# A change to a kernel

A Trainium2 kernel in raw Bass. Each change is traced through the code before it is run; then its result is given, and at the end why.

## The inputs

From the reference program:

~~~python
kernel_name = 'mk_xattn_seq_d4_seqx_r8_bd4a74'
~~~

The reference program's inputs, by name, type and shape:

~~~text
x: float32 [4, 256, 128]
ctx_1024: float32 [4, 256, 128]
mask_Bx1x1xS2_if1: int32 [4, 1, 1, 256]
mask_1x1xSxS2_ik0: int32 [1, 1, 256, 256]
mask_BxS2_ik0: int32 [4, 256]
L0_xattn_Wq1: float32 [16, 128, 8]
L0_xattn_Wk1: float32 [16, 128, 8]
L0_xattn_Wv1: float32 [16, 128, 8]
L0_xattn_Wq2: float32 [16, 128, 8]
L0_xattn_Wk2: float32 [16, 128, 8]
L0_xattn_Wv2: float32 [16, 128, 8]
L0_xattn_ln1_g: float32 [128]
L0_xattn_ln1_b: float32 [128]
L0_xattn_ln2_g: float32 [128]
L0_xattn_ln2_b: float32 [128]
L0_xattn_ln3_g: float32 [128]
L0_xattn_ln3_b: float32 [128]
L0_xattn_fc1_w: float32 [128, 128]
L0_xattn_fc1_b: float32 [128]
L0_xattn_fc2_w: float32 [128, 128]
L0_xattn_fc2_b: float32 [128]
L1_xattn_ln_g: float32 [128]
L1_xattn_ln_b: float32 [128]
L1_xattn_wq: float32 [128, 1024]
L1_xattn_bq: float32 [1024]
L1_xattn_wkv: float32 [128, 2048]
L1_xattn_bkv: float32 [2048]
L1_xattn_wo: float32 [1024, 128]
L1_xattn_bo: float32 [128]
L2_xattn_Wq1: float32 [128, 128]
L2_xattn_bq1: float32 [128]
L2_xattn_Wk1: float32 [128, 128]
L2_xattn_bk1: float32 [128]
L2_xattn_Wv1: float32 [128, 128]
L2_xattn_bv1: float32 [128]
L2_xattn_Wo1: float32 [128, 128]
L2_xattn_bo1: float32 [128]
L2_xattn_Wq2: float32 [128, 128]
L2_xattn_bq2: float32 [128]
L2_xattn_Wk2: float32 [128, 128]
L2_xattn_bk2: float32 [128]
L2_xattn_Wv2: float32 [128, 128]
L2_xattn_bv2: float32 [128]
L2_xattn_Wo2: float32 [128, 128]
L2_xattn_bo2: float32 [128]
L2_xattn_Wf1: float32 [512, 128]
L2_xattn_bf1: float32 [512]
L2_xattn_Wf2: float32 [128, 512]
L2_xattn_bf2: float32 [128]
L2_xattn_g1: float32 [128]
L2_xattn_be1: float32 [128]
L2_xattn_g2: float32 [128]
L2_xattn_be2: float32 [128]
L2_xattn_g3: float32 [128]
L2_xattn_be3: float32 [128]
L3_xattn_edge_fea: float32 [1]
L3_xattn_wq: float32 [128, 128]
L3_xattn_bq: float32 [128]
L3_xattn_wk: float32 [128, 128]
L3_xattn_bk: float32 [128]
L3_xattn_wv: float32 [128, 128]
L3_xattn_bv: float32 [128]
L3_xattn_gamma: float32 [128]
L3_xattn_beta: float32 [128]
~~~

## The kernel

This version passes the check below. Parts that the changes do not touch are left out, as marked.

~~~python
from contextlib import ExitStack
import numpy as np
import concourse.bass as bass
from concourse import mybir
F32 = mybir.dt.float32
BF16 = mybir.dt.bfloat16
I32 = mybir.dt.int32
ALU = mybir.AluOpType
ACT = mybir.ActivationFunctionType
AX = mybir.AxisListType
P = 128
B, S, D, H = 4, 256, 128, 16
DK = D // H
HS = 64
T = S // P
EPS = 1e-5
NEG = -(2.0 ** 126)
CAP = 2.0 ** 125
PAD = float(-2 ** 32 + 1)
PARTS = 3
# ... lines 21 to 24 left out
RING = 3
L0S, L0C, L1, L2S, L2C, L3 = range(6)
LAYERS = [L0S, L0C, L1, L2S, L2C, L3]
STEPS = [(layer, b) for layer in LAYERS for b in range(B)]
N = len(STEPS)
CAUSAL = (L0S, L1)
UNITS = 8
WEIGHTS = [("L0.q1", 128), ("L0.k1", 128), ("L0.v1", 128), ("L0.q2", 128), ("L0.k2", 128), ("L0.v2", 128),
           ("L0.fc1", 128), ("L0.fc2", 128), ("L1.q", 1024), ("L1.k", 1024), ("L1.v", 1024), ("L1.o", 1024),
           ("L2.q1", 128), ("L2.k1", 128), ("L2.v1", 128), ("L2.o1", 128),
           ("L2.q2", 128), ("L2.k2", 128), ("L2.v2", 128), ("L2.o2", 128), ("L2.f1", 512), ("L2.f2", 512),
# ... lines 36 to 46 stand in the diff
    for name, n in table:
        found[name] = (at, at + n)
# ... lines 49 to 61 left out
R_AT, R_N = offsets(ROWS)
# ... lines 63 to 67 left out
def narrow(n):
    return 0 <= n < N and STEPS[n][0] != L1
def wide(n):
    return 0 <= n < N and STEPS[n][0] == L1
# ... lines 72 to 110 stand in the diff
            if narrow(k + 1):
                plan.append(("s", k + 1, u))
            plan += pieces_at(k, u)
            if 0 <= k < N:
# ... lines 115 to 121 stand in the diff
def score_banks(n, v):
    g, t = divmod(v, T)
    if STEPS[n][0] in CAUSAL and t == 0:
        return [(t, 4 * g, 4, P)]
# ... lines 126 to 136 stand in the diff
    with ExitStack() as stack:
# ... lines 138 to 141 left out
        def sem(name):
            return stack.enter_context(nc.semaphore(name))
        w_sb = sb("w_sb", [P, RESIDENT + P])
        row_sb = sb("row_sb", [P, R_N])
# ... lines 146 to 153 left out
        v_sb = [sb(f"v_sb{b}", [P, T, H, 32]) for b in range(B)]
# ... lines 155 to 161 left out
        negmax = [sb(f"negmax{i}", [P, T, H]) for i in range(2)]
        nm_rest = sb("nm_rest", [P, T, 8])
        nm_parts = [sb(f"nm_parts{i}", [P, T, PARTS, 8], BF16) for i in range(2)]
        nm_rows = [sb(f"nm_rows{i}", [PARTS * 8, S], BF16) for i in range(2)]
        nm1 = sb("nm1", [P, T, 2])
        nm1_rest = sb("nm1_rest", [P, T, 2])
# ... lines 168 to 173 left out
        src_rows = sb("src_rows", [H, B, S], BF16)
        zero_row = sb("zero_row", [H, S], BF16)
        pad_row = sb("pad_row", [H, S], BF16)
        tgt_bias = sb("tgt_bias", [P, T, S], BF16)
        tgt_bias_t = sb("tgt_bias_t", [P, T, S], BF16)
        raw = [t[:, :, :].rearrange("p t n -> p (t n)") for t in v1_sb]
        int_tgt = raw[0][:, 0:4 * S].bitcast(I32).rearrange("p (w t k) -> p w t k", w=2, t=T)
        int_src = raw[0][0:H, 4 * S:8 * S].bitcast(I32).rearrange("p (b k) -> p b k", b=B)
        int_key = raw[1][:, 0:S].bitcast(I32)
        key_f = raw[1][:, S:2 * S]
        const_f = raw[1][:, 2 * S:2 * S + K_N - K_F32]
        key_min = sb("key_min", [P, 1])
        q_gate = sb("q_gate", [P, 1])
        q_gate_bias = sb("q_gate_bias", [P, 1])
        o_sb = sb("o_sb", [P, 4, S])
        res = [[sb(f"res{b}_{i}", [P, T, D]) for i in range(2)] for b in range(B)]
        ctx_sb = [sb(f"ctx_sb{b}", [P, T, D]) for b in range(B)]
        x_turned = [sb(f"x_turned{b}", [P, S]) for b in range(B)]
        ctx_turned = [sb(f"ctx_turned{b}", [P, S]) for b in range(B)]
        ctxm_turned = [sb(f"ctxm_turned{b}", [P, S]) for b in range(B)]
        kvn_turned = [sb(f"kvn_turned{b}", [P, S]) for b in range(B)]
        z_sb = sb("z_sb", [P, T, D])
        z_turned = sb("z_turned", [P, S])
        y_sb = sb("y_sb", [P, T, D])
        xh_sb = sb("xh_sb", [P, T, D])
        kvn_sb = sb("kvn_sb", [P, T, D])
# ... lines 200 to 203 left out
        mean_var = sb("mean_var", [P, T, 2])
        var_eps = sb("var_eps", [P, T])
        rstd = sb("rstd", [P, T])
        minus_half = sb("minus_half", [P, T])
        absmax = sb("absmax", [P, T])
        live0 = [sb(f"live0_{b}", [P, T]) for b in range(B)]
        live1 = [sb(f"live1_{b}", [P, T]) for b in range(B)]
# ... lines 211 to 213 left out
        m_ps = psum("m_ps", [P, 512])
        m_bf = m_ps[:, :].bitcast(BF16)
        small_loaded = sem("small_loaded")
        rows_loaded = sem("rows_loaded")
        ctx_t_loaded = sem("ctx_t_loaded")
# ... lines 219 to 224 stand in the diff
        dve_step = sem("dve_step")
        pool_step = sem("pool_step")
        stack_blank = [sem(f"stack_blank{i}") for i in range(RING)]
        v_blank = sem("v_blank")
        blank = sem("blank")
        consts_ready = sem("consts_ready")
        masks_ready = sem("masks_ready")
        work_full = sem("work_full")
        work_free = sem("work_free")
        s_full = sem("s_full")
        s_free = sem("s_free")
        st_full = sem("st_full")
        exp_done = sem("exp_done")
        pv_done = sem("pv_done")
# ... lines 239 to 242 left out
        stacked = [sem(f"stacked{i}") for i in range(RING)]
        key_row_ready = sem("key_row_ready")
        nm_parts_ready = sem("nm_parts_ready")
        nm_stacked = [sem(f"nm_stacked{i}") for i in range(2)]
        nm1_parts_ready = sem("nm1_parts_ready")
        x_ready = sem("x_ready")
        kv_ready = sem("kv_ready")
        y_ready = sem("y_ready")
        var_ready = sem("var_ready")
        rstd_ready = sem("rstd_ready")
        result_ready = sem("result_ready")
        stored = sem("stored")
        bounce = [nc.dram_tensor(f"bounce{i}", [2, PARTS, P, S], BF16, kind="Internal").ap() for i in range(2)]
# ... lines 256 to 258 left out
        def R(name, a=0, n=None):
            lo, hi = R_AT[name]
            return row_sb[:, lo + a:(hi if n is None else lo + a + n)]
        def R2(name):
            return R(name).unsqueeze(1).to_broadcast([P, T, D])
        def C(name, i=0):
            lo = C_AT[name][0] + i
            return col_sb[:, lo:lo + 1]
# ... lines 267 to 269 left out
            return const_bf[:, K_AT[name][0] - K_BF:K_AT[name][1] - K_BF]
# ... lines 271 to 282 stand in the diff
            sp.dma_start(x_turned[0][:, :], x_t[:, 0:S]).then_inc(x0_loaded, 16)
            sp.dma_start(w_sb[:, W_CUTS[0]:W_CUTS[1]], weights[:, W_CUTS[0]:W_CUTS[1]]).then_inc(w_loaded[0], 16)
            sp.dma_start(const_sb[:, :], consts[:, 0:K_F32]).then_inc(small_loaded, 16)
            sp.dma_start(const_f, consts[:, K_F32:K_N]).then_inc(small_loaded, 16)
            sp.dma_start(col_sb[:, :], cols).then_inc(small_loaded, 16)
            def blank_stack(i):
                for t in (q_stack[i], k_stack[i]):
                    rows_ = t[PARTS * PARTS * DK:ALL_ROWS, :, :].rearrange("p h q -> p (h q)").bitcast(F32)
                    sp.dma_start(rows_, fixed_rows).then_inc(stack_blank[i], 16)
            blank_stack(0)
            for b in range(1, B):
# ... lines 294 to 314 stand in the diff
                    sp.wait_ge(pv_done, UNITS * NARROW[j - RING] + UNITS)
                sp.wait_ge(bounced[j % 2], 16 * (j // 2 + 1))
                src = bounce[j % 2]
                for a in range(PARTS):
                    part = src[0, a].rearrange("(d h) q -> d (h q)", h=H)
                    sp.dma_start(q_stack[slot][24 * a:24 * a + 24, :, :].rearrange("p h q -> p (h q)"),
                                 part.unsqueeze(0).to_broadcast([PARTS, DK, H * S])).then_inc(stacked[slot], 16)
                every = src[1].rearrange("a (d h) q -> (a d) (h q)", h=H)
                sp.dma_start(k_stack[slot][0:72, :, :].rearrange("p h q -> p (h q)"),
                             every.unsqueeze(0).to_broadcast([PARTS, PARTS * DK, H * S])).then_inc(stacked[slot], 16)
                sp.dma_start(k_stack[slot][MASK_ROW:MASK_ROW + 1, :, :], row).then_inc(stacked[slot], 16)
            blank_stack(1)
            blank_stack(2)
            def late_weights(x):
                for name in LATE[x]:
# ... lines 330 to 336 stand in the diff
                        late_weights("first")
                    elif n == step_of(L2S, 0):
                        sp.wait_ge(work_full, WORK[("v", 2 * B - 1, 0)] + 1)
# ... lines 340 to 353 left out
        def _(pool):
            steps = [0]
            def then(ins):
                steps[0] += 1
                ins.then_inc(pool_step, 1)
                pool.wait_ge(pool_step, steps[0])
# ... lines 360 to 365 left out
            then(nc.gpsimd.memset(ones[:, :], 1.0))
# ... lines 367 to 393 stand in the diff
                return nc.tensor.matmul(o, lhs, rhs, start=start, stop=True, skip_group_check=True)
# ... lines 395 to 397 left out
            def bias(o, rhs):
# ... lines 399 to 401 left out
            def scores(n, v):
# ... lines 403 to 405 left out
                if v == 0:
# ... lines 407 to 413 stand in the diff
                    if i >= 2:
                        pe.wait_ge(s_free, i - 1)
# ... lines 416 to 521 left out
            def piece(kind, n, u):
# ... lines 523 to 574 left out
                if kind == "out":
# ... lines 576 to 585 left out
                    for t in range(T):
                        last = mm(m_ps[:, t * P:(t + 1) * P], z_turned[:, t * P:(t + 1) * P],
# ... lines 588 to 594 stand in the diff
                    if layer == L0S:
                        for t in range(T):
# ... lines 597 to 603 stand in the diff
                if kind == "ff1":
# ... lines 605 to 624 left out
                if kind.startswith("v1_"):
                    t, half = divmod(int(kind[-1]), 2)
# ... lines 627 to 629 left out
                raise ValueError(kind)
# ... lines 631 to 636 stand in the diff
                    times_v(n, u)
# ... lines 638 to 648 left out
        def _(act):
            def full(kind, n, u=0):
                act.wait_ge(work_full, WORK[(kind, n, u)] + 1)
            def biased(o, i, c):
                return nc.scalar.activation(o, i, ACT.Identity, bias=c, scale=1.0)
            act.wait_ge(small_loaded, 48)
            for kind, n, u in PLAN:
# ... lines 656 to 675 left out
                elif kind == "qk":
# ... lines 677 to 684 left out
                    if layer in (L0S, L0C):
                        both = m_ps[:, :].rearrange("p (w q) -> p w q", w=2)
                        nc.scalar.activation(first, both, ACT.Copy)
                        nc.scalar.activation(q[:, :, :], both, ACT.Copy).then_inc(work_free, 1)
# ... lines 689 to 695 stand in the diff
                                                     bias=q_gate_bias[:, :], scale=q_gate[:, :])
                            else:
                                biased(o[:, 0, :], m_ps[:, 0:S], C(bq))
                            ins = biased(o[:, 1, :], m_ps[:, S:2 * S], C(bk))
# ... lines 700 to 711 left out
                elif kind == "qk1":
# ... lines 713 to 718 left out
                    for e in range(2):
                        half = slice(HS * e, HS * e + HS)
                        lo = C_AT["L1.bq"][0] + u
# ... lines 722 to 730 stand in the diff
                        nc.scalar.activation(ctxm_turned[b][:, :], m_ps[:, S:2 * S], ACT.Copy)
                    nc.scalar.activation(x_turned[b][:, :], m_ps[:, 0:S], ACT.Copy).then_inc(work_free, 1)
# ... lines 733 to 746 left out
        def _(dve):
            steps = [0]
            def then(ins):
                steps[0] += 1
                ins.then_inc(dve_step, 1)
                dve.wait_ge(dve_step, steps[0])
            def full(kind, n, u=0):
                dve.wait_ge(work_full, WORK[(kind, n, u)] + 1)
            v = nc.vector
# ... lines 756 to 791 stand in the diff
                if sem_of is None:
                    then(ins)
                else:
                    ins.then_inc(sem_of, 1)
# ... lines 796 to 827 stand in the diff
                        i = SBANK[("s1", n, u, x)]
# ... lines 829 to 835 left out
                        dve.wait_ge(blank, 1)
# ... lines 837 to 843 stand in the diff
                    then(v.reciprocal(rec1[:, :], o_ps[:, S:2 * S]))
# ... lines 845 to 854 stand in the diff
                        v.tensor_scalar(q0_own[:, :], K("own_head"), q[:, 0, 0:1], None, ALU.mult).then_inc(q0_ready, 1)
# ... lines 856 to 858 left out
                elif kind == "count":
# ... lines 860 to 864 left out
                    dve.wait_ge(work_free, after_use(kind, n))
                    then(v.tensor_reduce(length[:, :], nonzero[:, :], AX.X, ALU.add))
# ... lines 867 to 887 stand in the diff
                    if kind == "v1_0" and b >= 2:
                        dve.wait_ge(pv_done, UNITS * (n - 2) + UNITS)
                    v.tensor_tensor(v1_sb[b % 2][:, t, half * 512:half * 512 + 512], m_ps[:, :],
                                    R("L1.bv", half * 512, 512), ALU.add).then_inc(work_free, 1)
                elif kind in ("turn0", "turn1"):
# ... lines 893 to 896 left out
                    if t == 0 and layer in (L2S, L2C) and Z_TURNS[n] > 1:
                        last = [m for m in Z_TURNS if m < n][-1]
# ... lines 899 to 978 stand in the diff
    c[:, slice(*K_AT["ident"])] = np.eye(P)
# ... lines 980 to 993 left out
def kernel(**inputs):
# ... lines 995 to 1003 left out
    def l2(name):
        return a[f"L2_xattn_{name}"]
    def l3(name):
        return a[f"L3_xattn_{name}"]
# ... lines 1008 to 1011 left out
    for i in "12":
# ... lines 1013 to 1016 left out
        w[f"L2.k{i}"] = by_depth(l2(f"Wk{i}").T)
# ... lines 1018 to 1025 stand in the diff
        r[f"L2.g{i}"], r[f"L2.be{i}"] = l2(f"g{i}"), l2(f"be{i}")
    def depth_col(v):
        return v.reshape(H, DK).T.reshape(P, 1)
# ... lines 1029 to 1035 stand in the diff
        "weights": np.concatenate([w[name] for name, _ in WEIGHTS], axis=1),
        "rows": np.concatenate([r[name] for name, _ in ROWS]).reshape(1, R_N),
# ... lines 1038 to 1050 left out
~~~

## The check

Each version is built for the chip and then run in the instruction-level simulator with its race detector on. The run must end, and the outputs must be finite and agree with the reference within bounds. A version can fail by a data race, a semaphore race, a deadlock, NaN or inf, wrong values, a read of memory that it has not written, or a refusal by the build. The simulator fills memory that was never written with NaN and refuses most reads of bytes that still belong to an earlier tile.

## Change 1, to the kernel above

~~~diff
--- before.py
+++ after.py
@@ -36,11 +36,10 @@
            ("L3.q", 128), ("L3.k", 128), ("L3.v", 128)]
 ROWS = [("L0.g1", 128), ("L0.b1", 128), ("L0.g2", 128), ("L0.b2", 128), ("L0.g3", 128), ("L0.b3", 128),
         ("L0.fc2b", 128), ("L1.g", 128), ("L1.b", 128), ("L1.bv", 1024), ("L1.bo", 128),
-        ("L2.bv1", 128), ("L2.bo1", 128), ("L2.g1", 128), ("L2.be1", 128),
-        ("L2.bv2", 128), ("L2.bo2", 128), ("L2.g2", 128), ("L2.be2", 128),
+        ("L2.bo1", 128), ("L2.g1", 128), ("L2.be1", 128), ("L2.bo2", 128), ("L2.g2", 128), ("L2.be2", 128),
         ("L2.bf2", 128), ("L2.g3", 128), ("L2.be3", 128), ("L3.bv", 128), ("L3.g", 128), ("L3.b", 128)]
 COLS = [("L0.fc1b", 1), ("L1.bq", 8), ("L1.bk", 8), ("L2.bq1", 1), ("L2.bk1", 1), ("L2.bq2", 1), ("L2.bk2", 1),
-        ("L2.bf1", 4), ("L3.bq", 1), ("L3.bk", 1)]
+        ("L2.bf1", 4), ("L2.bv1", 1), ("L2.bv2", 1), ("L3.bq", 1), ("L3.bk", 1)]
 CONSTS = [("own_head", 16), ("key", 256), ("ident", 128), ("causal", 128), ("causalT", 128), ("pick", 256)]
 def offsets(table):
     at, found = 0, {}
@@ -72,39 +71,49 @@
 NARROW = [n for n in range(N) if narrow(n)]
 ORD = {n: j for j, n in enumerate(NARROW)}
 TAILS = {
-    L0S: [("turn0", 0), ("turn1", 0.5), ("x_turn", 4), ("kv_turn", 6)],
-    L0C: [("turn0", 0), ("turn1", 0.5), ("x_turn", 3), ("ff1", 4), ("ff2", 5), ("y_turn", 9)],
+    L0S: [("turn0", 0), ("turn1", 1.5), ("sum", 2), ("norm", 3), ("live", 4.5), ("x_turn", 6)],
+    L0C: [("turn0", 0), ("turn1", 1.5), ("sum", 2), ("norm", 3), ("x_turn", 4), ("ff1", 5.5), ("ff2", 6.5),
+          ("norm2", 7.5), ("again", 8.5), ("norm3", 9.5), ("y_turn", 10)],
     L1: [("out", 0), ("x_turn", 1)],
-    L2S: [("turn0", 0), ("turn1", 0.5), ("z_turn", 1.5), ("out", 2.5), ("x_turn", 5)],
-    L2C: [("turn0", 0), ("turn1", 0.5), ("z_turn", 1.5), ("out", 2.5), ("x_turn", 5), ("ff1a", 5.5), ("ff1b", 6),
-          ("ff2", 7), ("y_turn", 9)],
-    L3: [("turn0", 0), ("turn1", 0.5)],
+    L2S: [("turn0", 0), ("turn1", 1.5), ("z_turn", 2), ("out", 3), ("norm", 4), ("x_turn", 5.5)],
+    L2C: [("turn0", 0), ("turn1", 1.5), ("z_turn", 2), ("out", 3), ("norm", 4), ("x_turn", 5.5),
+          ("ff1a", 6), ("ff1b", 6.5), ("ff2", 7.5), ("norm2", 8.5), ("y_turn", 9.5)],
+    L3: [("turn0", 0), ("turn1", 1.5), ("sum", 2), ("norm", 3)],
 }
-BEFORE_WIDE = [("turn0", 0), ("turn1", 0.5), ("x_turn", 2), ("ff1", 3), ("ff2", 4), ("y_turn", 5)]
+BEFORE_WIDE = [("turn0", 0), ("turn1", 1), ("sum", 2), ("norm", 2.5), ("x_turn", 3), ("ff1", 3.5), ("ff2", 4),
+               ("norm2", 4.5), ("again", 5), ("norm3", 5.5), ("y_turn", 6)]
+NO_BANK = ("st", "pv", "s", "s1", "sum", "norm", "live", "norm2", "again", "norm3", "split", "kv_sum", "kv_norm",
+           "masks")
 def pieces_at(k, at):
     got = []
+    for n, half, p in ((k, 1, 1), (k + 1, 0, 5)):
+        if narrow(n) and p == at:
+            got.append(("nm", n, half))
     for n, place in ((k - 2, at + UNITS), (k - 1, at)):
         if 0 <= n < N:
             tail = BEFORE_WIDE if STEPS[n] == (L0C, B - 1) else TAILS[STEPS[n][0]]
             got += [(name, n, 0) for name, p in tail if p == place]
     if narrow(k + 2):
         counted = STEPS[k + 2][0] in (L0S, L0C)
-        got += [(name, k + 2, 0) for name, p in (("qk", 2), ("count", 3), ("v", 3.5))
+        got += [(name, k + 2, 0) for name, p in (("qk", 2.5), ("split", 3.5), ("count", 4.5), ("v", 5.5))
                 if p == at and (name != "count" or counted)]
+    if wide(k + 2):
+        places = (3.5, 4.5, 5.5) if narrow(k) else (6.5, 7, 7.5)
+        got += [(name, k + 2, 0) for name, p in zip(("kv_sum", "kv_norm", "kv_turn"), places) if p == at]
     if wide(k + 1):
         got += [(f"v1_{i}", k + 1, 0) for i, p in enumerate((1, 3, 5, 7)) if p == at]
-    for n, half, p in ((k + 1, 0, 5), (k, 1, 1)):
-        if narrow(n) and p == at:
-            got.append(("nm", n, half))
+    if k == B - 1 and at in MASKS_AT:
+        got.append(("masks", k, MASKS_AT.index(at)))
     return got
+MASKS_AT = (0.5, 5.5, 6.5, 7.5)
 def make_plan():
     plan = []
     for k in range(-2, N + 2):
         for u in range(UNITS):
             i = UNITS * k + u
-            for name, ahead in (("qk1", 3), ("s1", 2)):
+            for name, ahead in (("s1", 2), ("qk1", 3)):
                 n, p = divmod(i + ahead, UNITS)
-                if i >= 0 and wide(n):
+                if wide(n):
                     plan.append((name, n, p))
             if 0 <= i + 1 < UNITS * N:
                 plan.append(("st", *divmod(i + 1, UNITS)))
@@ -115,7 +124,7 @@
                 plan.append(("pv", k, u))
             plan += pieces_at(k, u + 0.5)
             n, p = divmod(i + 2, UNITS)
-            if i >= 0 and wide(n):
+            if wide(n):
                 plan.append(("nm1", n, p))
     return plan
 PLAN = make_plan()
@@ -126,11 +135,15 @@
     return [(t, 4 * g + 2 * x, 2, S) for x in range(2)]
 def number(events):
     return {e: i for i, e in enumerate(events)}
-WORK = number([e for e in PLAN if e[0] not in ("st", "pv", "s", "s1")])
+WORK = number([e for e in PLAN if e[0] not in NO_BANK])
 SBANK = number([(kind, n, v, x) for kind, n, v in PLAN if kind in ("s", "s1")
                 for x in range(len(score_banks(n, v)) if kind == "s" else 2)])
 def after_use(kind, n, u=0):
     return WORK[(kind, n, u)] + 1
+NORMS = number([e for e in PLAN if e[0] in ("sum", "again", "kv_sum", "ff2") or e[0] == "out" and narrow(e[1])])
+ADDED = {("y_turn", L0C): (1, "L1.bo"), ("x_turn", L1): (0, "L2.bo1"), ("x_turn", L2S): (1, "L2.bo2"),
+         ("x_turn", L2C): (0, "L2.bf2"), ("y_turn", L2C): (1, "L3.bv")}
+ADDS = number([(kind, STEPS[n]) for kind, n, _ in PLAN if 0 <= n < N and (kind, STEPS[n][0]) in ADDED])
 OUSE = number([(n, h) for n in range(N) for h in range(UNITS if wide(n) else 2)])
 def attention_stack_program(nc, x, x_t, ctx, ctx_t, weights, rows, cols, consts, fixed_rows, src_mask, tgt_mask, tgt_mask_t,
                             key_mask, out):
@@ -219,6 +232,8 @@
         x0_loaded = sem("x0_loaded")
         x_loaded = sem("x_loaded")
         tok_loaded = sem("tok_loaded")
+        ctx_loaded = sem("ctx_loaded")
+        bias_added = sem("bias_added")
         w_loaded = [sem(f"w_loaded{i}") for i in range(len(W_CUTS) - 1)]
         late_loaded = {x: sem(f"late_loaded_{x}") for x in LATE}
         masks_loaded = sem("masks_loaded")
@@ -271,12 +286,17 @@
         def by_head(ap, heads):
             return ap.unsqueeze(1).to_broadcast([ap.shape[0], heads, ap.shape[1]])
         def has(name):
-            return {n: i + 1 for i, n in enumerate(n for n in range(N) if (name, n, 0) in WORK)}
-        X_TURNS, Y_TURNS, Z_TURNS = has("x_turn"), has("y_turn"), has("z_turn")
-        KV_TURNS, COUNTS = has("kv_turn"), has("count")
+            return {n: i + 1 for i, n in enumerate(n for n in NARROW if (name, n, 0) in WORK)}
+        X_TURNS, Y_TURNS, Z_TURNS, COUNTS = has("x_turn"), has("y_turn"), has("z_turn"), has("count")
         def step_of(layer, b):
             return STEPS.index((layer, b))
         STARTS_IN = {L0S: 0, L0C: 1, L1: 1, L2S: 0, L2C: 1, L3: 1}
+        def split(engine, then_, src, rest_, p):
+            then_(engine.tensor_scalar(src, src, CAP, None, ALU.min))
+            then_(engine.tensor_copy(p(0), src))
+            then_(engine.tensor_tensor(rest_, src, p(0), ALU.subtract))
+            then_(engine.tensor_copy(p(1), rest_))
+            return engine.tensor_tensor(p(2), rest_, p(1), ALU.subtract)
         block = stack.enter_context(nc.Block())
         @block.sync
         def _(sp):
@@ -294,21 +314,22 @@
                 sp.dma_start(x_turned[b][:, :], x_t[:, b * S:(b + 1) * S]).then_inc(x_loaded, 16)
             for b in range(B):
                 sp.dma_start(res[b][0][:, :, :], x[b].rearrange("(t p) d -> p t d", p=P)).then_inc(tok_loaded, 16)
-                sp.dma_start(ctx_sb[b][:, :, :], ctx[b].rearrange("(t p) d -> p t d", p=P)).then_inc(tok_loaded, 16)
-            def stack_step(n):
-                j, layer, b = ORD[n], *STEPS[n]
-                slot = j % RING
+            def store_parts(n):
+                j = ORD[n]
                 sp.wait_ge(parts_ready, j + 1)
                 if j >= 2:
                     sp.wait_ge(stacked[(j - 2) % RING], 16 * 5 * ((j - 2) // RING + 1))
                 sp.dma_start(bounce[j % 2].rearrange("w a p q -> p (w a) q"),
                              parts[j % 2][:, :, :, :].rearrange("p w a q -> p (w a) q")).then_inc(bounced[j % 2], 16)
+            def stack_step(n):
+                j, layer, b = ORD[n], *STEPS[n]
+                slot = j % RING
                 if layer in (L0S, L0C):
                     sp.wait_ge(key_row_ready, COUNTS[n])
                     row = key_row[b][:, :]
                 else:
                     if j == ORD[step_of(L2S, 0)]:
-                        sp.wait_ge(masks_ready, 1)
+                        sp.wait_ge(masks_ready, len(MASKS_AT))
                     row = {L2S: zero_row[:, :], L2C: src_rows[:, b, :], L3: pad_row[:, :]}[layer]
                 sp.wait_ge(stack_blank[slot], 32)
                 if j >= RING:
@@ -330,7 +351,9 @@
                     lo, hi = W_AT[name]
                     sp.dma_start(W(name), weights[:, lo:hi]).then_inc(late_loaded[x], 16)
             for kind, n, half in PLAN:
-                if kind == "v" and narrow(n):
+                if kind == "split":
+                    store_parts(n)
+                elif kind == "v":
                     stack_step(n)
                     if n == B:
                         sp.wait_ge(work_full, WORK[("v", B - 1, 0)] + 1)
@@ -367,27 +390,43 @@
             then(nc.gpsimd.memset(nm1_parts[:, :, :], 0.0))
             nc.gpsimd.memset(minus_half[:, :], -0.5).then_inc(blank, 1)
             pool.wait_ge(blank, 1)
+            for b in range(B):
+                pool.dma_start(ctx_sb[b][:, :, :], ctx[b].rearrange("(t p) d -> p t d", p=P)).then_inc(ctx_loaded, 16)
+            pool.wait_ge(stacked[0], 16 * 5)
+            pool.dma_start(row_sb[:, :], rows.to_broadcast([P, R_N])).then_inc(rows_loaded, 16)
             for i in range(1, len(W_CUTS) - 1):
                 a, z = W_CUTS[i], W_CUTS[i + 1]
                 pool.dma_start(w_sb[:, a:z], weights[:, a:z]).then_inc(w_loaded[i], 16)
-            pool.dma_start(row_sb[:, :], rows.to_broadcast([P, R_N])).then_inc(rows_loaded, 16)
-            for b in range(B):
-                pool.dma_start(ctx_turned[b][:, :], ctx_t[:, b * S:(b + 1) * S]).then_inc(ctx_t_loaded, 16)
-            pool.dma_start(int_src[:, :, :], src_mask.to_broadcast([H, B * S])).then_inc(masks_loaded, 16)
-            pool.dma_start(int_tgt[:, 0, :, :], tgt_mask.rearrange("(t p) k -> p t k", p=P)).then_inc(masks_loaded, 16)
-            pool.dma_start(int_tgt[:, 1, :, :], tgt_mask_t.rearrange("(t p) k -> p t k", p=P)).then_inc(masks_loaded, 16)
-            for d in range(DK):
-                pool.dma_start(int_key[H * d:H * d + H, :],
-                               key_mask.unsqueeze(1).to_broadcast([B, H // B, S])).then_inc(masks_loaded, 16)
-            norms = [0]
-            def inverse_root():
-                norms[0] += 1
-                pool.wait_ge(var_ready, norms[0])
-                then(nc.gpsimd.tensor_scalar(var_eps[:, :], mean_var[:, :, 1], EPS, None, ALU.add))
-                nc.gpsimd.tensor_tensor(rstd[:, :], var_eps[:, :], minus_half[:, :], ALU.pow).then_inc(rstd_ready, 1)
-            for kind, n, _ in PLAN:
-                for _ in range(norms_after(kind, n)):
-                    inverse_root()
+            def other_loads():
+                pool.dma_start(int_src[:, :, :], src_mask.to_broadcast([H, B * S])).then_inc(masks_loaded, 16)
+                for i, m in enumerate((tgt_mask, tgt_mask_t)):
+                    pool.dma_start(int_tgt[:, i, :, :], m.rearrange("(t p) k -> p t k", p=P)).then_inc(masks_loaded, 16)
+                for d in range(DK):
+                    pool.dma_start(int_key[H * d:H * d + H, :],
+                                   key_mask.unsqueeze(1).to_broadcast([B, H // B, S])).then_inc(masks_loaded, 16)
+                for b in range(B):
+                    pool.dma_start(ctx_turned[b][:, :], ctx_t[:, b * S:(b + 1) * S]).then_inc(ctx_t_loaded, 16)
+            for kind, n, u in PLAN:
+                layer, b = STEPS[n] if 0 <= n < N else (None, None)
+                if kind == "s" and u % 4 == 3:
+                    j, half = ORD[n], u // 4
+                    pool.wait_ge(s_free, SBANK[("s", n, u, len(score_banks(n, u)) - 1)] + 1)
+                    if j:
+                        pool.wait_ge(work_full, after_use("nm", NARROW[j - 1], half))
+                    p = nm_parts[half]
+                    split(nc.gpsimd, then, negmax[j % 2][:, :, 8 * half:8 * half + 8], nm_rest[:, :, :],
+                          lambda a: p[:, :, a, :]).then_inc(nm_parts_ready, 1)
+                if (kind, n, u) in NORMS:
+                    pool.wait_ge(var_ready, NORMS[(kind, n, u)] + 1)
+                    then(nc.gpsimd.tensor_scalar(var_eps[:, :], mean_var[:, :, 1], EPS, None, ALU.add))
+                    nc.gpsimd.tensor_tensor(rstd[:, :], var_eps[:, :], minus_half[:, :], ALU.pow).then_inc(rstd_ready, 1)
+                if (kind, layer) in ADDED:
+                    buffer, bias = ADDED[(kind, layer)]
+                    pool.wait_ge(work_full, after_use(kind, n))
+                    nc.gpsimd.tensor_tensor(res[b][buffer][:, :, :], res[b][buffer][:, :, :], R2(bias),
+                                            ALU.add).then_inc(bias_added, 1)
+                if (kind, n) == ("s", 1) and u == 0:
+                    other_loads()
         @block.tensor
         def _(pe):
             def mm(o, lhs, rhs, start):
@@ -407,7 +446,7 @@
                     pe.wait_ge(stacked[j % RING], 16 * 5 * (j // RING + 1))
                     pe.wait_ge(stack_blank[j % RING], 32)
                     if n == step_of(L2S, 0):
-                        pe.wait_ge(masks_ready, 1)
+                        pe.wait_ge(masks_ready, len(MASKS_AT))
                 for x, (t, h0, heads, keys) in enumerate(score_banks(n, v)):
                     i = SBANK[("s", n, v, x)]
                     ps = s_ps[i % 2]
@@ -588,7 +627,8 @@
                                   W("L2.o1" if layer == L2S else "L2.o2"), t == 0)
                     return last
                 if kind == "x_turn":
-                    pe.wait_ge(x_ready, X_TURNS[n])
+                    if layer != L1:
+                        pe.wait_ge(x_ready, X_TURNS[n])
                     r = res[b][x_buffer(layer)]
                     for t in range(T):
                         last = turn(m_ps[:, t * P:(t + 1) * P], r[:, t, :])
@@ -597,7 +637,7 @@
                             last = turn(m_ps[:, S + t * P:S + (t + 1) * P], ctxm_sb[:, t, :])
                     return last
                 if kind == "kv_turn":
-                    pe.wait_ge(kv_ready, KV_TURNS[n])
+                    pe.wait_ge(kv_ready, b + 1)
                     for t in range(T):
                         last = turn(m_ps[:, t * P:(t + 1) * P], kvn_sb[:, t, :])
                     return last
@@ -631,6 +671,8 @@
             pe.wait_ge(small_loaded, 48)
             pe.wait_ge(consts_ready, 2)
             for kind, n, u in PLAN:
+                if kind in NO_BANK and kind not in ("st", "pv", "s", "s1"):
+                    continue
                 if kind == "st":
                     scores_t(n, u)
                 elif kind == "pv":
@@ -689,7 +731,7 @@
                     else:
                         bq, bk = {L2S: ("L2.bq1", "L2.bk1"), L2C: ("L2.bq2", "L2.bk2"), L3: ("L3.bq", "L3.bk")}[layer]
                         if layer == L3 and b == 0:
-                            act.wait_ge(masks_ready, 1)
+                            act.wait_ge(masks_ready, len(MASKS_AT))
                         for o in (first, q):
                             if layer == L3:
                                 nc.scalar.activation(o[:, 0, :], m_ps[:, 0:S], ACT.Identity,
@@ -722,9 +764,19 @@
                         nc.scalar.activation(q1_sb[pair % 3][half, e, :], m_ps[half, 0:S], ACT.Identity,
                                              bias=col_sb[half, lo:lo + 1], scale=1.0)
                     biased(k1_sb[pair % 3][:, :], m_ps[:, S:2 * S], C("L1.bk", u)).then_inc(work_free, 1)
+                elif kind == "v":
+                    full(kind, n)
+                    if n >= B:
+                        act.wait_ge(pv_done, UNITS * (n - B) + UNITS)
+                    else:
+                        act.wait_ge(v_blank, b + 1)
+                    for t in range(T):
+                        ins = nc.scalar.activation(v_sb[b][:, t, :, 0:DK],
+                                                   m_ps[:, t * P:(t + 1) * P].rearrange("p (h d) -> p h d", d=DK), ACT.Copy)
+                    ins.then_inc(work_free, 1)
                 elif kind == "z_turn":
                     full(kind, n)
-                    nc.scalar.activation(z_turned[:, :], m_ps[:, 0:S], ACT.Copy).then_inc(work_free, 1)
+                    biased(z_turned[:, :], m_ps[:, 0:S], C("L2.bv1" if layer == L2S else "L2.bv2")).then_inc(work_free, 1)
                 elif kind == "x_turn":
                     full(kind, n)
                     if layer == L0S:
@@ -756,36 +808,35 @@
             dve.wait_ge(small_loaded, 48)
             v.tensor_copy(const_bf[:, 0:P], K("ident")).then_inc(consts_ready, 1)
             v.tensor_copy(const_bf[:, P:K_N - K_BF], const_f).then_inc(consts_ready, 1)
-            dve.wait_ge(tok_loaded, 16 * 2 * B)
-            for b in range(B):
-                then(v.tensor_reduce(absmax[:, :], res[b][0][:, :, :], AX.X, ALU.max, apply_absolute_value=True))
-                then(v.tensor_scalar(live0[b][:, :], absmax[:, :], 0.0, None, ALU.not_equal))
-            def masks():
-                dve.wait_ge(masks_loaded, 16 * (3 + DK))
-                then(v.tensor_scalar(src_rows[:, :, :], int_src[:, :, :], 0.0, NEG, ALU.is_equal, ALU.mult))
-                then(v.tensor_scalar(tgt_bias[:, :, :], int_tgt[:, 0, :, :], 0.0, NEG, ALU.is_equal, ALU.mult))
-                then(v.tensor_scalar(tgt_bias_t[:, :, :], int_tgt[:, 1, :, :], 0.0, NEG, ALU.is_equal, ALU.mult))
-                then(v.tensor_copy(key_f[:, :], int_key[:, :]))
-                then(v.tensor_reduce(key_min[:, :], key_f[:, :], AX.X, ALU.min))
-                then(v.tensor_scalar(q_gate[:, :], key_min[:, :], 0.0, None, ALU.is_equal))
-                then(v.tensor_tensor(q_gate_bias[:, :], q_gate[:, :], C("L3.bq"), ALU.mult))
-                v.tensor_scalar(pad_row[:, :], key_f[0:H, :], key_min[0:H, :], PAD * DK ** 0.5, ALU.subtract,
-                                ALU.mult).then_inc(masks_ready, 1)
-            norms = [0]
-            def layer_norm(o, y, g, beta, sem_of=None):
+            def masks(part):
+                if part == 0:
+                    dve.wait_ge(masks_loaded, 16 * (3 + DK))
+                    v.tensor_scalar(src_rows[:, :, :], int_src[:, :, :], 0.0, NEG, ALU.is_equal,
+                                    ALU.mult).then_inc(masks_ready, 1)
+                elif part <= 2:
+                    v.tensor_scalar((tgt_bias, tgt_bias_t)[part - 1][:, :, :], int_tgt[:, part - 1, :, :], 0.0, NEG,
+                                    ALU.is_equal, ALU.mult).then_inc(masks_ready, 1)
+                else:
+                    then(v.tensor_copy(key_f[:, :], int_key[:, :]))
+                    then(v.tensor_reduce(key_min[:, :], key_f[:, :], AX.X, ALU.min))
+                    then(v.tensor_scalar(q_gate[:, :], key_min[:, :], 0.0, None, ALU.is_equal))
+                    then(v.tensor_tensor(q_gate_bias[:, :], q_gate[:, :], C("L3.bq"), ALU.mult))
+                    v.tensor_scalar(pad_row[:, :], key_f[0:H, :], key_min[0:H, :], PAD * DK ** 0.5, ALU.subtract,
+                                    ALU.mult).then_inc(masks_ready, 1)
+            def moments(y):
                 for t in range(T):
                     ins = v.bn_stats(stats[:, t, :], y[:, t, :])
                 then(ins)
                 for t in range(T):
                     ins = v.bn_aggr(mean_var[:, t, :], stats[:, t, :])
                 ins.then_inc(var_ready, 1)
-                norms[0] += 1
-                dve.wait_ge(var_ready, norms[0])
+            def normalise(o, y, g, beta, summed, sem_of=None):
+                dve.wait_ge(var_ready, NORMS[summed] + 1)
                 for t in range(T):
                     ins = v.scalar_tensor_tensor(out=xh_sb[:, t, :], in0=y[:, t, :], scalar=mean_var[:, t, 0:1],
                                                  in1=R(g), op0=ALU.subtract, op1=ALU.mult)
                 then(ins)
-                dve.wait_ge(rstd_ready, norms[0])
+                dve.wait_ge(rstd_ready, NORMS[summed] + 1)
                 for t in range(T):
                     ins = v.scalar_tensor_tensor(out=o[:, t, :], in0=xh_sb[:, t, :], scalar=rstd[:, t:t + 1],
                                                  in1=R(beta), op0=ALU.mult, op1=ALU.add)
@@ -796,32 +847,19 @@
             def row_mask(live, r):
                 then(v.tensor_reduce(absmax[:, :], r[:, :, :], AX.X, ALU.max, apply_absolute_value=True))
                 then(v.tensor_scalar(live[:, :], absmax[:, :], 0.0, None, ALU.not_equal))
-            def split(src, rest_, p):
-                then(v.tensor_scalar(src, src, CAP, None, ALU.min))
-                then(v.tensor_copy(p(0), src))
-                then(v.tensor_tensor(rest_, src, p(0), ALU.subtract))
-                then(v.tensor_copy(p(1), rest_))
-                return v.tensor_tensor(p(2), rest_, p(1), ALU.subtract)
             for kind, n, u in PLAN:
                 layer, b = STEPS[n]
                 old = res[b][STARTS_IN[layer]]
                 if kind == "s":
                     j = ORD[n]
+                    if j >= 2 and u % 4 == 0:
+                        dve.wait_ge(nm_parts_ready, 2 * (j - 2) + u // 4 + 1)
                     for x, (t, h0, heads, keys) in enumerate(score_banks(n, u)):
                         i = SBANK[("s", n, u, x)]
                         dve.wait_ge(s_full, i + 1)
                         v.tensor_reduce(negmax[j % 2][:, t, h0:h0 + heads],
                                         s_ps[i % 2][:, 0:heads * keys].rearrange("p (h k) -> p h k", h=heads),
                                         AX.X, ALU.max, negate=True).then_inc(s_free, 1)
-                        last_bank = i + 1
-                    if u % 4 == 3:
-                        half = u // 4
-                        dve.wait_ge(s_free, last_bank)
-                        if j:
-                            dve.wait_ge(work_full, WORK[("nm", NARROW[j - 1], half)] + 1)
-                        p = nm_parts[half]
-                        split(negmax[j % 2][:, :, 8 * half:8 * half + 8], nm_rest[:, :, :],
-                              lambda a: p[:, :, a, :]).then_inc(nm_parts_ready, 1)
                 elif kind == "s1":
                     pair = UNITS * b + u
                     for x, t in enumerate((1, 0)):
@@ -837,7 +875,7 @@
                     if pair:
                         pn, pu = divmod(UNITS * n + u - 1, UNITS)
                         dve.wait_ge(work_full, WORK[("nm1", pn, pu)] + 1)
-                    split(nm1[:, :, :], nm1_rest[:, :, :],
+                    split(v, then, nm1[:, :, :], nm1_rest[:, :, :],
                           lambda a: nm1_parts[:, :, 2 * a:2 * a + 2]).then_inc(nm1_parts_ready, 1)
                 elif kind == "pv" and wide(n):
                     dve.wait_ge(pv_done, UNITS * n + u + 1)
@@ -845,10 +883,10 @@
                     if u == 0 and b:
                         dve.wait_ge(work_full, WORK[("out", n - 1, 0)] + 1)
                     v.tensor_tensor(ctx1_t[:, u, :], o_ps[:, 0:S], rec1[:, :], ALU.mult).then_inc(o_free, 1)
-                elif kind == "qk":
+                elif kind == "split":
                     j = ORD[n]
                     q, p = qk_sb[j % 2], parts[j % 2]
-                    dve.wait_ge(work_free, after_use(kind, n))
+                    dve.wait_ge(work_free, after_use("qk", n))
                     if layer in (L0S, L0C):
                         if COUNTS[n] > 1:
                             dve.wait_ge(work_full, WORK[("count", n - 1, 0)] + 1)
@@ -867,21 +905,10 @@
                     lo, hi = K_AT["key"]
                     v.tensor_scalar(key_row[b][:, :], const_sb[0:H, lo:hi], length[:, :], NEG, ALU.is_ge,
                                     ALU.mult).then_inc(key_row_ready, 1)
-                elif kind == "v":
-                    full(kind, n)
-                    if n >= B:
-                        dve.wait_ge(pv_done, UNITS * (n - B) + UNITS)
-                    else:
-                        dve.wait_ge(v_blank, b + 1)
-                    o = v_sb[b][:, :, :, 0:DK]
-                    i = m_ps[:, 0:S].rearrange("p (t h d) -> p t h d", t=T, d=DK)
-                    bv = {L2S: "L2.bv1", L2C: "L2.bv2", L3: "L3.bv"}.get(layer)
-                    for t in range(T):
-                        if bv is None:
-                            ins = v.tensor_copy(o[:, t], i[:, t])
-                        else:
-                            ins = v.tensor_tensor(o[:, t], i[:, t], R(bv).rearrange("p (h d) -> p h d", d=DK), ALU.add)
-                    ins.then_inc(work_free, 1)
+                    if layer == L0S:
+                        if b == 0:
+                            dve.wait_ge(tok_loaded, 16 * B)
+                        row_mask(live0[b], res[b][0])
                 elif kind.startswith("v1_"):
                     t, half = divmod(int(kind[-1]), 2)
                     full(kind, n)
@@ -899,80 +926,91 @@
                         dve.wait_ge(work_full, WORK[("z_turn", last, 0)] + 1)
                     v.tensor_tensor(z_sb[:, t, :].rearrange("p (h d) -> p h d", d=DK), heads[:, :, 0:DK],
                                     rec[:, :].unsqueeze(2).to_broadcast([P, H, DK]), ALU.mult).then_inc(work_free, 1)
-                    if t == 0:
-                        continue
-                    dve.wait_ge(work_free, after_use(kind, n))
+                elif kind == "sum":
+                    dve.wait_ge(work_free, after_use("turn1", n))
+                    if layer == L3:
+                        dve.wait_ge(bias_added, ADDS[("y_turn", (L2C, b))] + 1)
+                        then(v.tensor_tensor(y_sb[:, :, :], z_sb[:, :, :], old[:, :, :], ALU.add))
+                    else:
+                        live = live0[b] if layer == L0S else live1[b]
+                        for t in range(T):
+                            ins = v.scalar_tensor_tensor(out=y_sb[:, t, :], in0=z_sb[:, t, :], scalar=live[:, t:t + 1],
+                                                         in1=old[:, t, :], op0=ALU.mult, op1=ALU.add)
+                        then(ins)
+                    moments(y_sb)
+                elif kind == "norm":
                     if n == 0:
                         dve.wait_ge(rows_loaded, 16)
-                    if layer in (L2S, L2C):
-                        continue
-                    if layer == L3:
-                        then(v.tensor_tensor(y_sb[:, :, :], z_sb[:, :, :], old[:, :, :], ALU.add))
-                        layer_norm(res[b][0][:, :, :], y_sb, "L3.g", "L3.b", result_ready)
-                        continue
-                    live = live0[b] if layer == L0S else live1[b]
-                    for t in range(T):
-                        ins = v.scalar_tensor_tensor(out=y_sb[:, t, :], in0=z_sb[:, t, :], scalar=live[:, t:t + 1],
-                                                     in1=old[:, t, :], op0=ALU.mult, op1=ALU.add)
-                    then(ins)
-                    if layer == L0C:
-                        layer_norm(res[b][0][:, :, :], y_sb, "L0.g2", "L0.b2", x_ready)
-                        continue
-                    layer_norm(res[b][1][:, :, :], y_sb, "L0.g1", "L0.b1")
+                    if layer == L0S:
+                        normalise(res[b][1], y_sb, "L0.g1", "L0.b1", ("sum", n, 0))
+                    elif layer == L0C:
+                        normalise(res[b][0], y_sb, "L0.g2", "L0.b2", ("sum", n, 0), x_ready)
+                    elif layer == L2S:
+                        normalise(res[b][1], y_sb, "L2.g1", "L2.be1", ("out", n, 0), x_ready)
+                    elif layer == L2C:
+                        normalise(res[b][0], y_sb, "L2.g2", "L2.be2", ("out", n, 0), x_ready)
+                    else:
+                        normalise(res[b][0], y_sb, "L3.g", "L3.b", ("sum", n, 0), result_ready)
+                elif kind == "live":
                     row_mask(live1[b], res[b][1])
-                    if b:
+                    if b == 0:
+                        dve.wait_ge(ctx_loaded, 16 * B)
+                    else:
                         dve.wait_ge(work_full, WORK[("x_turn", n - 1, 0)] + 1)
                     for t in range(T):
                         ins = v.tensor_scalar(ctxm_sb[:, t, :], ctx_sb[b][:, t, :], live1[b][:, t:t + 1], None, ALU.mult)
                     ins.then_inc(x_ready, 1)
-                    if b:
-                        dve.wait_ge(work_full, WORK[("kv_turn", n - 1, 0)] + 1)
-                    layer_norm(kvn_sb[:, :, :], ctx_sb[b], "L1.g", "L1.b", kv_ready)
+                elif kind == "kv_sum":
+                    moments(ctx_sb[b])
+                elif kind == "kv_norm":
+                    dve.wait_ge(work_full, kvn_last_read(kind, n))
+                    normalise(kvn_sb, ctx_sb[b], "L1.g", "L1.b", ("kv_sum", n, 0), kv_ready)
                 elif kind == "out":
                     full(kind, n)
-                    bo = {L1: "L1.bo", L2S: "L2.bo1", L2C: "L2.bo2"}[layer]
-                    v.tensor_tensor(y_sb[:, :, :], m_ps[:, 0:S].rearrange("p (t d) -> p t d", t=T), old[:, :, :],
+                    added = {L1: ("y_turn", (L0C, b)), L2S: ("x_turn", (L1, b)), L2C: ("x_turn", (L2S, b))}[layer]
+                    dve.wait_ge(bias_added, ADDS[added] + 1)
+                    summed = res[b][0] if layer == L1 else y_sb
+                    v.tensor_tensor(summed[:, :, :], m_ps[:, 0:S].rearrange("p (t d) -> p t d", t=T), old[:, :, :],
                                     ALU.add).then_inc(work_free, 1)
-                    dve.wait_ge(work_free, after_use(kind, n))
-                    if layer == L1:
-                        v.tensor_tensor(res[b][0][:, :, :], y_sb[:, :, :], R2(bo), ALU.add).then_inc(x_ready, 1)
-                    else:
-                        then(v.tensor_tensor(y_sb[:, :, :], y_sb[:, :, :], R2(bo), ALU.add))
-                        g, be = ("L2.g1", "L2.be1") if layer == L2S else ("L2.g2", "L2.be2")
-                        layer_norm(res[b][x_buffer(layer)][:, :, :], y_sb, g, be, x_ready)
+                    if layer != L1:
+                        dve.wait_ge(work_free, after_use(kind, n))
+                        moments(y_sb)
                 elif kind == "ff2":
                     full(kind, n)
-                    bf, g, be = ("L0.fc2b", "L0.g3", "L0.b3") if layer == L0C else ("L2.bf2", "L2.g3", "L2.be3")
-                    x2 = res[b][0]
-                    v.tensor_tensor(z_sb[:, :, :], m_ps[:, 0:S].rearrange("p (t d) -> p t d", t=T), R2(bf),
-                                    ALU.add).then_inc(work_free, 1)
-                    dve.wait_ge(work_free, after_use(kind, n))
                     if layer == L0C:
+                        v.tensor_tensor(xh_sb[:, :, :], m_ps[:, 0:S].rearrange("p (t d) -> p t d", t=T), R2("L0.fc2b"),
+                                        ALU.add).then_inc(work_free, 1)
+                        dve.wait_ge(work_free, after_use(kind, n))
                         for t in range(T):
-                            ins = v.scalar_tensor_tensor(out=y_sb[:, t, :], in0=z_sb[:, t, :],
-                                                         scalar=live0[b][:, t:t + 1], in1=x2[:, t, :],
+                            ins = v.scalar_tensor_tensor(out=y_sb[:, t, :], in0=xh_sb[:, t, :],
+                                                         scalar=live0[b][:, t:t + 1], in1=res[b][0][:, t, :],
                                                          op0=ALU.mult, op1=ALU.add)
                         then(ins)
-                        layer_norm(res[b][1][:, :, :], y_sb, g, be)
-                        last = ("y_turn", n - 1, 0) if b else ("kv_turn", step_of(L0S, B - 1), 0)
-                        dve.wait_ge(work_full, WORK[last] + 1)
-                        layer_norm(kvn_sb[:, :, :], res[b][1], "L1.g", "L1.b", y_ready)
                     else:
-                        then(v.tensor_tensor(y_sb[:, :, :], z_sb[:, :, :], x2[:, :, :], ALU.add))
-                        layer_norm(res[b][1][:, :, :], y_sb, g, be, y_ready)
-                elif kind == "x_turn" and n == step_of(L0C, 0):
-                    masks()
+                        dve.wait_ge(bias_added, ADDS[("x_turn", (L2C, b))] + 1)
+                        v.tensor_tensor(y_sb[:, :, :], m_ps[:, 0:S].rearrange("p (t d) -> p t d", t=T), res[b][0][:, :, :],
+                                        ALU.add).then_inc(work_free, 1)
+                        dve.wait_ge(work_free, after_use(kind, n))
+                    moments(y_sb)
+                elif kind == "norm2":
+                    if layer == L0C:
+                        normalise(res[b][1], y_sb, "L0.g3", "L0.b3", ("ff2", n, 0))
+                    else:
+                        normalise(res[b][1], y_sb, "L2.g3", "L2.be3", ("ff2", n, 0), y_ready)
+                elif kind == "again":
+                    moments(res[b][1])
+                elif kind == "norm3":
+                    last = kvn_last_read(kind, n)
+                    if last:
+                        dve.wait_ge(work_full, last)
+                    normalise(kvn_sb, res[b][1], "L1.g", "L1.b", ("again", n, 0), y_ready)
+                elif kind == "masks":
+                    masks(u)
+def kvn_last_read(kind, n):
+    reads = [e for e in PLAN[:PLAN.index((kind, n, 0))] if e[0] == "kv_turn" or e[0] == "y_turn" and STEPS[e[1]][0] == L0C]
+    return WORK[reads[-1]] + 1 if reads else 0
 def x_buffer(layer):
     return {L0S: 1, L0C: 0, L1: 0, L2S: 1, L2C: 0}[layer]
-def norms_after(kind, n):
-    layer = STEPS[n][0]
-    if kind == "turn1":
-        return {L0S: 2, L0C: 1, L2S: 0, L2C: 0, L3: 1}[layer]
-    if kind == "out":
-        return {L1: 0, L2S: 1, L2C: 1}[layer]
-    if kind == "ff2":
-        return {L0C: 2, L2C: 1}[layer]
-    return 0
 def shape_constants():
     c = np.zeros((P, K_N), np.float32)
     i = np.arange(P)
@@ -1018,8 +1056,7 @@
         w[f"L2.v{i}"] = l2(f"Wv{i}").T
         w[f"L2.o{i}"] = l2(f"Wo{i}").T
     r = {"L0.fc2b": l0("fc2_b"), "L1.g": a["L1_xattn_ln_g"], "L1.b": a["L1_xattn_ln_b"],
-         "L1.bv": a["L1_xattn_bkv"][H * HS:], "L1.bo": a["L1_xattn_bo"], "L2.bv1": l2("bv1"), "L2.bo1": l2("bo1"),
-         "L2.bv2": l2("bv2"), "L2.bo2": l2("bo2"), "L2.bf2": l2("bf2"), "L3.bv": l3("bv"), "L3.g": l3("gamma"),
+         "L1.bv": a["L1_xattn_bkv"][H * HS:], "L1.bo": a["L1_xattn_bo"], "L2.bo1": l2("bo1"), "L2.bo2": l2("bo2"), "L2.bf2": l2("bf2"), "L3.bv": l3("bv"), "L3.g": l3("gamma"),
          "L3.b": l3("beta")}
     for i in "123":
         r[f"L0.g{i}"], r[f"L0.b{i}"] = l0(f"ln{i}_g"), l0(f"ln{i}_b")
@@ -1029,7 +1066,8 @@
     c = {"L0.fc1b": l0("fc1_b").reshape(P, 1), "L1.bq": a["L1_xattn_bq"].reshape(UNITS, P).T,
          "L1.bk": a["L1_xattn_bkv"][:H * HS].reshape(UNITS, P).T, "L2.bq1": depth_col(l2("bq1")),
          "L2.bk1": depth_col(l2("bk1")), "L2.bq2": depth_col(l2("bq2")), "L2.bk2": depth_col(l2("bk2")),
-         "L2.bf1": l2("bf1").reshape(4, P).T, "L3.bq": depth_col(l3("bq")), "L3.bk": depth_col(l3("bk"))}
+         "L2.bf1": l2("bf1").reshape(4, P).T,
+         "L2.bv1": l2("bv1").reshape(P, 1), "L2.bv2": l2("bv2").reshape(P, 1), "L3.bq": depth_col(l3("bq")), "L3.bk": depth_col(l3("bk"))}
     tgt = a["mask_1x1xSxS2_ik0"].reshape(S, S)
     arrays = {
         "x": a["x"], "x_t": a["x"].reshape(B * S, D).T, "ctx": a["ctx_1024"], "ctx_t": a["ctx_1024"].reshape(B * S, D).T,
~~~

### Trace

1. The hunks, in order.
 - ROWS/COLS: `L2.bv1`, `L2.bv2` move from row_sb to col_sb.
 - TAILS, BEFORE_WIDE, `pieces_at`, `make_plan`: new bankless events `sum`, `norm`, `live`, `norm2`, `again`, `norm3`, `split`, `kv_sum`, `kv_norm`, `masks`; kv_turn belongs to L1.
 - WORK, NORMS, ADDS: new numbering.
 - Semaphores `ctx_loaded`, `bias_added`; `masks_ready` now counts 4.
 - SP: `store_parts` is separated from `stack_step`.
 - Pool: new load order, a wait on `stacked[0]`, the negmax split, norms, bias adds.
 - PE: x_ready is dropped for L1; kv_ready becomes b+1.
 - ACT: takes `v`; z_turn gains a bias.
 - DVE: layer_norm becomes `moments` and `normalise`; masks come in four parts; ff2 uses xh_sb.
 - Host: arrays follow the tables.

2. Start-up. Can `pool.wait_ge(stacked[0], 16 * 5)` block its own cause? `stack_step(0)` issues three q DMAs, one k DMA and one mask row, 5*16 = 80. It needs `parts_ready` 1, `bounced[0]`, `key_row_ready` and `stack_blank[0]`. The first three come from qk(0), split(0) and count(0), at places 2.5, 3.5 and 4.5 of k=-2, and `stack_blank[0]` from SP's own `blank_stack(0)`. SP loads the first weight cut, x and the tokens itself. `v_blank` and the constants are signalled before Pool's plan loop. PE may stall at v(0) for later weights, but SP's `kind == "v"` branch does not wait for PE's v. W_CUTS is left out; on the printed lines there is no cycle.

3. First reads of the loads. `tok_loaded` gets B increments of 16, and count(0) waits for 64 before `row_mask`. sum(0) comes later on DVE. `ctx_loaded` is waited for at 64 in live(0), before any `ctx_sb` read. `rows_loaded` is waited for in norm(0); sum(0) reads no row. Pool itself never waits on rows_loaded before its adds. Its first add follows work_full of y_turn(4), which follows y_ready from DVE, which passed norm(0). That chain orders the load.

4. The negmax split on Pool. For j=0, s(0,3) waits `s_free` at its last bank number plus 1, so DVE's heads 0..7 are complete; s(0,7) covers 8..15. For j=2, DVE overwrites `negmax[0]` at u=0 after nm_parts_ready >= 1, and at u=4 after >= 2, exactly the splits of j=0. For j=19 the values are 35 and 36. nm_parts[half] is rewritten only after work_full of nm(j-1, half), after PE has used it. nm_rest is Pool-only and each step is waited for by `then`; each core meets its own partitions. The last subtract increments nm_parts_ready. Closed.

5. Can one mean_var be overwritten between `moments` and `normalise`? At k=5, n=4: sum 2, norm 3, ff2 6.5, norm2 7.5; at k=6 again 0.5, norm3 1.5, y_turn 2, then sum(5) 2. At k=6 also kv_sum(8) 3.5, kv_norm 4.5, before ff2(5) 6.5. At k=8: again(6) 0.5, norm3(6) 1.5, sum(7) 2, norm 2.5, ff2 4, norm2 4.5, again 5, norm3 5.5, kv_sum(10) 6.5, kv_norm 7. For L2C: out 3, norm 4, ff2 7.5, norm2 at 0.5 of the next k. Every pair is adjacent. NORMS lists sum, again, kv_sum, ff2 and narrow out, exactly the five `moments` callers. Pool has read mean_var before rstd_ready, which DVE awaits. rstd is rewritten only after a later var_ready from the DVE queue, which the Trainium skill describes as strict FIFO.

6. kvn_sb reuse. norm3(4) at k=6, 1.5 has no earlier reader, so 0 and no wait. kv_norm(8) at 4.5 waits for y_turn(4), placed at 2. norm3(5) at k=7, 1.5 waits for kv_turn(8), at k=6, 5.5. norm3(7) waits for y_turn(6), at k=8, 2. kv_norm(11) at k=9 waits for kv_turn(10). kv_ready values 1..4 match L1's b+1. v1 of step 8 starts at k=7, after both turns.

7. Bias adds in place. y_turn(4) completes, then Pool adds L1.bo to res[0][1]; again and norm3 had read it before y_ready. out(8) waits for bias_added. L1 out writes res[b][0]; x_turn(8) reads it; Pool adds L2.bo1; out(12) waits. x_turn(12) leads to buffer 1 for out(16); x_turn(16) to buffer 0 for ff2(16); y_turn(16) to buffer 1 for sum(20). STARTS_IN gives 1, 0, 1, 1 for L1, L2S, L2C, L3, and ff2 reads buffer 0. ADDS follows Pool's order.

8. Is x_turn of L1 unordered without x_ready? out increments work_free on the very instruction that writes res[b][0]. x_turn writes the single `m_ps`, so PE needs out's release first. The PE wait itself is in left-out lines; the printed lines show no other bank to escape through. `has` over NARROW keeps X_TURNS equal to the remaining x_ready increments: L0S in live, the others in norm.

9. v on ACT. v(n) waits for pv_done of n-4 or v_blank b+1, and work_free is incremented by the second copy. ScalarE may read PSUM, and the output is strided SBUF. Normalised weights sum to one, so bv can enter after attention: z_turned has features on partitions and `l2("bv1").reshape(P, 1)` matches; L3.bv enters the residual. The algebra holds.

10. split, masks and z_sb. split(n) waits for qk's release; store_parts(j) waits for stacking j-2, issued at v earlier. Mask loads are issued at s(1,0), k=0; the parts run at k=3 with exactly four increments, matching `len(MASKS_AT)`. DVE overwrites raw[0] with v1 only at k=7. ff2 in xh_sb stays on DVE and is consumed with `then` before normalise writes it.

11. Plan-order waiting. x_turn(0) at k=1, 6 precedes qk(4) at k=2, 2.5. y_turn(16) at k=18, 1.5 precedes qk(20) at 2.5. x_turn(11) at k=12 precedes qk(15) at k=13. Swapping s1 and qk1 leaves qk1 one unit ahead. No engine waits on a later event.

12. Forecast. No fault follows from the printed lines. The riskiest new access is Pool's in-place add on res while other engines use the residuals; `pool.wait_ge(work_full, after_use(kind, n))` and the `bias_added` waits close it. The remaining doubt lies in left-out waits on PE, ACT and SP. A pass is expected.

Verdict before the run: it passes the check (chance of passing: 80 in 100).

### Result

The version passed the check.

## Why change 1 passed

A near version deadlocked:

~~~text
DeadlockException: Deadlock detected!
simulate(): machine quiescent with 15 timeline(s) still parked — deadlock:
  Core 0: DVE waits for PE, PE waits for DVE.
  Core 0: DVE is stuck at I-8541 (EventSemaphore, just before kernel.py:917): work_full (Sem125) is 112 and must be >= 114. PE I-3022 (Matmult, kernel.py:437) would add 1, but comes 1 instruction after I-3021, where PE is stuck; 167 more instructions would add to it.
  Core 0: PE is stuck at I-3021 (Matmult, kernel.py:437): x_ready (Sem145) is 8 and must be >= 9. DVE I-9111 (TensorScalarPtr, kernel.py:841) wo
~~~

From that version to this one:

~~~diff
--- before.py
+++ after.py
@@ -287,7 +287,6 @@
             return ap.unsqueeze(1).to_broadcast([ap.shape[0], heads, ap.shape[1]])
         def has(name):
-            return {n: i + 1 for i, n in enumerate(n for n in range(N) if (name, n, 0) in WORK)}
-        X_TURNS, Y_TURNS, Z_TURNS = has("x_turn"), has("y_turn"), has("z_turn")
-        COUNTS = has("count")
+            return {n: i + 1 for i, n in enumerate(n for n in NARROW if (name, n, 0) in WORK)}
+        X_TURNS, Y_TURNS, Z_TURNS, COUNTS = has("x_turn"), has("y_turn"), has("z_turn"), has("count")
         def step_of(layer, b):
             return STEPS.index((layer, b))
@@ -629,5 +628,6 @@
                     return last
                 if kind == "x_turn":
-                    pe.wait_ge(x_ready, X_TURNS[n])
+                    if layer != L1:
+                        pe.wait_ge(x_ready, X_TURNS[n])
                     r = res[b][x_buffer(layer)]
                     for t in range(T):
~~~

The easiest break was the x_ready count. In this version DVE's L1 `out` no longer increments `x_ready`: its only increment goes to `work_free`, on the instruction that writes `res[b][0]`. The increments left are 4 in L0S `live` and 4 each in `norm` of L0C, L2S and L2C, 16 in all.

The near version numbered x_turns over all N steps and made PE wait for each. L0S and L0C supply 8 increments; the first L1 x_turn, n=8, has `X_TURNS[8]` = 9. The message shows exactly this: PE stuck with x_ready "8 and must be >= 9", and DVE stuck on work_full 112, which needs 114 and so cannot advance without PE.

Two lines cure it together. `for n in NARROW` drops L1 from the numbering, so x_turn(12) needs 9, which norm(12) supplies. `if layer != L1:` skips the wait for L1. With only the second, x_turn(12) would still ask for 13 (not run).

The L1 x_turn stays ordered after the write because it reuses `m_ps`, whose release by `out` is that same write's `work_free`; PE's wait for it is likely in left-out lines, and the clean run under the race detector agrees. The rule, from the code and the message: a wait's number must not exceed the increments that the producers still make before they need the waiting engine to go on.

On a chip. No chip run of this version is shown, and a pass in the simulator leaves that open.

The trace in hindsight. The forecast was right. Step 8 decided it: it tied `out`'s `work_free` increment to the `res[b][0]` write and matched X_TURNS over NARROW with the remaining x_ready increments, though it did not spell out 16. Step 2 is false in its words "does not wait for PE's v": at `n == B` SP does wait for work_full of v(B-1); at step 0, its subject, there is no such wait. Step 8 rested on PE's bank wait in left-out lines and step 2 on the unprinted W_CUTS; the run settles both for the simulator only.

To carry over. When a change takes a semaphore increment from one kind of step, recount both the consumer's wait and the table that numbers the later waits, then find which other semaphore still orders the data written there.
